# Latent attention followed by a top-2 mixture-of-experts feed-forward with shared expert

A Trainium2 kernel in raw Bass, and a series of changes to it. Each change is traced through the code, then its result is given.

The kernel handles 2048 tokens in four chunks of 512, and each chunk runs attention over eight head pairs and then 17 experts, one of them shared. The tensor engine projects, scores and multiplies into the eight PSUM banks, the scalar engine takes exponentials into the eight-slot ring `Pr` and cuts weights into high parts, and the vector engine makes low parts, maxima and norms. The gpsimd engine adds the probabilities of each head pair into one of two halves of `Pacc`, which `part_sums` reduces. SP streams raw expert weights through the two halves of `stage` and stores each chunk's `lnt`. Counting semaphores order all of this, and several are seeded by memsets at the start of the vector queue so that the first ring slots are free.

## The inputs

The reference program's inputs, by name, type and shape:

~~~text
L0_attn_x: float32 [1, 2048, 256]
L0_attn_wq: float32 [256, 3072]
L0_attn_wkv_a: float32 [256, 128]
L0_attn_wkv_b: float32 [64, 4096]
L0_attn_wo: float32 [2048, 256]
L0_attn_kv_norm_scale: float32 [64]
L0_ffn_gate_w: float32 [256, 16]
L0_ffn_expert_bias: float32 [16]
L0_ffn_shared_gate_w: float32 [256, 128]
L0_ffn_shared_up_w: float32 [256, 128]
L0_ffn_shared_down_w: float32 [128, 256]
L0_ffn_experts_gate_up: float32 [16, 256, 256]
L0_ffn_experts_down: float32 [16, 128, 256]
~~~

## The kernel

This version passes the check below. Parts that the changes do not touch are left out, as marked.

~~~python
from contextlib import ExitStack
import concourse.bass as bass
from concourse import mybir
F32 = mybir.dt.float32
F16 = mybir.dt.float16
BF16 = mybir.dt.bfloat16
U32 = mybir.dt.uint32
ALU = mybir.AluOpType
ACT = mybir.ActivationFunctionType
AX = mybir.AxisListType
P = 128
S, E = 2048, 256
NT = S // P
KE = E // P
H, NOPE, ROPE, VD, LORA = 16, 128, 64, 128, 64
QH = NOPE + ROPE
DK = LORA + ROPE
NP = H // 2
CQ = 512
NC = S // CQ
TC = CQ // P
NE, F = 16, 128
NX = NE + 1
SM_SCALE = float(QH) ** -0.5
LN_EPS, RMS_EPS = 1e-5, 1e-6
WS = 64.0
LAG = 2
ST_RING, MX_RING, P_RING = 4, 2, 8
NEG = -1e30
C_ID, C_COS, C_SIN = 0, P, P + NT * ROPE // 2
C_SEL = C_SIN + NT * ROPE
C_BLK = C_SEL + TC * P
C_IOTA = C_BLK + TC * P
C_END = C_IOTA + NE
def attention_moe(nc, x, wq, wkv_a, wkv_b, wo, kv_scale, gate_w, bias, sh_gate, sh_up, sh_down,
                  ex_gu, ex_down, c32_d, c16_d, out):
    with ExitStack() as ctx:
        def sb(name, shape, dt=F32):
            return ctx.enter_context(nc.sbuf_tensor(name, shape, dt))
        def sem(name):
            return ctx.enter_context(nc.semaphore(name))
# ... lines 42 to 49 left out
        WO = sb("WO", [P, NP, E])
# ... lines 51 to 75 left out
        A = sb("A", [P, 8192])
        B = sb("B", [P, 4096])
        C = sb("C", [P, 4096])
        D = sb("D", [P, 4608])
# ... lines 80 to 102 left out
        OT = C[:, :]
# ... lines 104 to 117 left out
        ps = ctx.enter_context(nc.psum_tensor("ps", [P, 8, 512], F32))
        BK_O, BK_M = 6, 7
        in_const, in_x, in_wa, in_wq, in_wkvb, in_wo = map(sem, (
            "in_const", "in_x", "in_wa", "in_wq", "in_wkvb", "in_wo"))
        stats_done, var_ready, std_ready = map(sem, ("stats_done", "var_ready", "std_ready"))
        xn_ready, xt_ready, xh_done, xl_done = map(sem, ("xn_ready", "xt_ready", "xh_done", "xl_done"))
        kva_ready, kva_done = map(sem, ("kva_ready", "kva_done"))
        kfin_ready, kt_ready, kh_done, kl_done = map(sem, ("kfin_ready", "kt_ready", "kh_done", "kl_done"))
        wt_ready, wt_done, wf_ready, wfh_done, wfl_done = map(sem, (
            "wt_ready", "wt_done", "wf_ready", "wfh_done", "wfl_done"))
        small_hi, small_lo, pe_hi, pe_lo = map(sem, ("small_hi", "small_lo", "pe_hi", "pe_lo"))
        dve_seq = sem("dve_seq")
        dm_zero = sem("dm_zero")
        q_ready, q_done, rope_mul, rope_done, qt_ready, qh_done, ql_done = map(sem, (
            "q_ready", "q_done", "rope_mul", "rope_done", "qt_ready", "qh_done", "ql_done"))
        mx_ready, mx_free, m_ready, mt_ready, d_ready = map(sem, (
            "mx_ready", "mx_free", "m_ready", "mt_ready", "d_ready"))
        st_ready, exp_done, pv_done, sum_done, l_done, o_free = map(sem, (
            "st_ready", "exp_done", "pv_done", "sum_done", "l_done", "o_free"))
        raw_gu_in = [sem(f"raw_gu_in_{r}") for r in range(2)]
        raw_dn_in = [sem(f"raw_dn_in_{r}") for r in range(2)]
        shared_in, raw_hi, raw_lo = map(sem, ("shared_in", "raw_hi", "raw_lo"))
        den_ready, rl_ready, t1_ready, on_ready, t2_ready, ont_ready, mo_ready, ysb_ready = map(sem, (
            "den_ready", "rl_ready", "t1_ready", "on_ready", "t2_ready", "ont_ready", "mo_ready", "ysb_ready"))
        xr_in, xn2_ready, xt2_ready, x2h_done, x2l_done = map(sem, (
            "xr_in", "xn2_ready", "xt2_ready", "x2h_done", "x2l_done"))
        log_ready, sig_ready, comb_ready = map(sem, ("log_ready", "sig_ready", "comb_ready"))
        gu_ready, silu_done, h_ready, ht_ready, hh_done, hl_done, dn_done, y_ready, y_done = map(sem, (
            "gu_ready", "silu_done", "h_ready", "ht_ready", "hh_done", "hl_done", "dn_done", "y_ready", "y_done"))
        out_ready, out_done = map(sem, ("out_ready", "out_done"))
        CR_EXP, CR_PV, CR_SUM, CR_MX, CR_L, CR_O, CR = ST_RING, P_RING, P_RING, MX_RING, 2, 1, 2
        def units(qc):
            return 2 * TC * (qc + 1)
        def first_unit(qc):
            return sum(NP * units(q) for q in range(qc))
        STEPS = 2 * NX
        x_tiles = x.rearrange("b (t p) e -> p (b t) e", p=P)
        out_tiles = out.rearrange("b (t p) e -> p (b t) e", p=P)
        gu_d = ex_gu.rearrange("e (k p) f -> e p k f", p=P)
        block = ctx.enter_context(nc.Block())
        @block.sync
        def _(sp):
            sp.dma_start(xs[:, 0:8, :], x_tiles[:, 0:8, :]).then_inc(in_x, 16)
            sp.dma_start(xs[:, 8:16, :], x_tiles[:, 8:16, :]).then_inc(in_x, 16)
            sp.dma_start(wq_raw, wq.rearrange("(k p) (h c) -> p k h c", p=P, c=QH)).then_inc(in_wq, 16)
            sp.dma_start(wo_raw, wo.rearrange("(h p) e -> p h e", p=P)).then_inc(in_wo, 16)
            def load_expert(e, r):
                sp.wait_ge(raw_lo, e + 1)
                sp.dma_start(stage[:, r, 0:KE * 2 * F].rearrange("p (k f) -> p k f", k=KE),
                             gu_d[e]).then_inc(raw_gu_in[r], 16)
                sp.dma_start(stage[:, r, KE * 2 * F:], ex_down[e]).then_inc(raw_dn_in[r], 16)
            sp.wait_ge(wf_ready, H)
            with sp.Fori(0, NE // 2) as i:
                for r in range(2):
                    load_expert(2 * i + r, r)
            sp.wait_ge(raw_lo, NE + 1)
            for k in range(KE):
                c = k * 2 * F
                sp.dma_start(stage[:, 0, c:c + F], sh_gate[k * P:(k + 1) * P, :]).then_inc(shared_in, 16)
                sp.dma_start(stage[:, 0, c + F:c + 2 * F], sh_up[k * P:(k + 1) * P, :]).then_inc(shared_in, 16)
            sp.dma_start(stage[:, 0, KE * 2 * F:], sh_down).then_inc(shared_in, 16)
            for qc in range(NC):
                sp.wait_ge(st_ready, first_unit(qc + 1))
                sp.dma_start(xr, x_tiles[:, qc * TC:(qc + 1) * TC, :]).then_inc(xr_in, 16)
                sp.wait_ge(out_ready, qc + 1)
                sp.dma_start(out_tiles[:, qc * TC:(qc + 1) * TC, :], lnt).then_inc(out_done, 16)
            sp.wait_ge(out_done, 16 * NC)
        @block.gpsimd
        def _(pool):
            def add_up(qc, p, half):
                KT = TC * (qc + 1)
                n0 = first_unit(qc) + p * units(qc)
                pool.wait_ge(l_done, qc * NP + p + 1)
                for kt in range(1, KT):
                    c0 = max(kt - TC * qc, 0) * P
                    for s in range(2):
                        n, i = n0 + 2 * kt + s, 2 * kt + s
                        pool.wait_ge(exp_done, CR_EXP + n + 1)
                        acc = Pacc[:, half, s, :]
                        if kt == 1:
                            ins = nc.gpsimd.tensor_tensor(acc[:, c0:], Pr[:, s, c0:], Pr[:, i, c0:], ALU.add)
                            if c0:
                                ins = nc.gpsimd.tensor_copy(acc[:, 0:c0], Pr[:, s, 0:c0])
                            ins.then_inc(sum_done, 1 + 2 * s)
                        else:
                            pool.wait_ge(sum_done, CR_SUM + n - 1)
                            nc.gpsimd.tensor_tensor(acc[:, c0:], acc[:, c0:], Pr[:, i % P_RING, c0:],
                                                    ALU.add).then_inc(sum_done, 1)
            for qc in range(NC):
                with pool.Fori(0, NP // 2) as i:
                    add_up(qc, 2 * i, 0)
                    add_up(qc, 2 * i + 1, 1)
        @block.scalar
        def _(act):
            act.dma_start(c32[:, :], c32_d).then_inc(in_const, 16)
            act.dma_start(c16[:, :], c16_d).then_inc(in_const, 16)
            act.dma_start(wsm[:, :, 0:DK], wkv_a.rearrange("(k p) c -> p k c", p=P)).then_inc(in_wa, 16)
            act.dma_start(wsm[:, :, DK:], gate_w.rearrange("(k p) c -> p k c", p=P)).then_inc(in_wa, 16)
            act.dma_start(kvs[:, :], kv_scale.rearrange("(a c) -> a c", a=1).broadcast_to([P, LORA])).then_inc(in_wa, 16)
            act.dma_start(biasb[:, :], bias.rearrange("(a c) -> a c", a=1).broadcast_to([P, NE])).then_inc(in_wa, 16)
            act.dma_start(wkvb_raw[0:LORA], wkv_b.rearrange("c (h n) -> c h n", h=H)).then_inc(in_wkvb, 16)
            def copy(dst, src, scale=1.0):
                return nc.scalar.activation(dst, src, ACT.Copy, scale=scale)
            act.wait_ge(in_wa, 64)
            copy(wsmh[:, :, :], wsm[:, :, :], WS).then_inc(small_hi, 1)
# ... lines 223 to 253 left out
            def scores_to_probs(qc, p):
                KT = TC * (qc + 1)
                n0 = first_unit(qc) + p * units(qc)
                for i in range(2 * KT):
                    n = n0 + i
                    c0 = max(i // 2 - TC * qc, 0) * P
                    act.wait_ge(st_ready, n + 1)
                    act.wait_ge(pv_done, n + 1)
                    act.wait_ge(sum_done, n + 1)
                    nc.scalar.activation(Pr[:, i % P_RING, c0:], ps[:, i % ST_RING, c0:], ACT.Exp,
                                         scale=SM_SCALE).then_inc(exp_done, 1)
                act.wait_ge(pv_done, CR_PV + n0 + 2 * KT)
                copy(OT[:, bass.ds(p * CQ, CQ)], ps[:, BK_O, :]).then_inc(o_free, 1)
                if qc == 0:
                    for r in range(2):
                        cut_expert(p, r)
            def cut_expert(p, r):
                e = 2 * p + r
                act.wait_ge(raw_gu_in[r], (p + 1) * 16)
                act.wait_ge(raw_dn_in[r], (p + 1) * 16)
                copy(WEh[:, e, :], stage[:, r, :], WS).then_inc(raw_hi, 1)
            for qc in range(NC):
                if qc == 0:
                    act.wait_ge(pe_lo, 1)
                    act.wait_ge(wfl_done, H)
                def q_out(tile, g):
                    n = qc * NT + tile * 4 + g
                    act.wait_ge(q_ready, n + 1)
                    copy(qs[:, g, :], ps[:, g % 2, :], 1 / WS).then_inc(q_done, 1)
                def q_high(tile, g):
                    n = qc * NT + tile * 4 + g
                    act.wait_ge(qt_ready, n + 1)
                    dst = QTh.rearrange("p (h q) -> p h q", h=H)[:, 4 * g:4 * g + 4, bass.ds(tile * P, P)]
                    copy(dst, ps[:, 2 + g % 2, :].rearrange("p (h q) -> p h q", h=4)).then_inc(qh_done, 1)
                q_out(0, 0)
                with act.Fori(0, TC - 1) as i:
                    for g in range(1, 5):
                        q_out(i + g // 4, g % 4)
                        q_high(i, g - 1)
                for g in range(1, 4):
                    q_out(TC - 1, g)
                    q_high(TC - 1, g - 1)
                q_high(TC - 1, 3)
                if qc:
                    act.wait_ge(out_done, 16 * qc)
                with act.Fori(0, NP) as p:
                    scores_to_probs(qc, p)
                if qc == 0:
                    act.wait_ge(shared_in, 80)
                    copy(WEh[:, NE, :], stage[:, 0, :], WS).then_inc(raw_hi, 1)
                for j in range(TC):
                    for b in range(2):
                        act.wait_ge(t2_ready, (qc * TC + j) * 2 + b + 1)
                        copy(OnT[:, j % 2, 4 * b:4 * b + 4, :],
                             ps[:, 2 + b, :].rearrange("p (n q) -> p n q", n=4)).then_inc(ont_ready, 1)
                    act.wait_ge(mo_ready, qc * TC + j + 1)
                    copy(ysb[:, j, :], ps[:, 4 + j % 2, 0:E]).then_inc(ysb_ready, 1)
                for r in range(2):
# ... lines 312 to 319 left out
                def silu(n, r):
                    act.wait_ge(gu_ready, n + 1)
                    act.wait_ge(h_ready, n + 1)
                    nc.scalar.activation(sg[:, r], ps[:, r, :].rearrange("p (t f) -> p t f", t=2)[:, :, 0:F],
                                         ACT.Silu, scale=1 / WS).then_inc(silu_done, 1)
                def h_high(n, r):
                    act.wait_ge(ht_ready, CR + n + 1)
                    act.wait_ge(dn_done, n + 1)
                    copy(hh[:, r, :], ps[:, 2 + r, 0:E]).then_inc(hh_done, 1)
# ... lines 329 to 345 left out
        def _(dve):
            steps = [0]
            def link(ins):
                steps[0] += 1
                ins.then_inc(dve_seq, 1)
                dve.wait_ge(dve_seq, steps[0])
            V = nc.vector
            V.memset(mxp[:, 0, 0, 0:1], 0.0).then_inc(exp_done, CR_EXP)
            V.memset(mxp[:, 0, 0, 1:2], 0.0).then_inc(pv_done, CR_PV)
            V.memset(mxp[:, 0, 0, 2:3], 0.0).then_inc(sum_done, CR_SUM)
            V.memset(mxp[:, 0, 0, 3:4], 0.0).then_inc(mx_free, CR_MX)
            V.memset(mxp[:, 0, 1, 0:1], 0.0).then_inc(l_done, CR_L)
            V.memset(mxp[:, 0, 1, 1:2], 0.0).then_inc(o_free, CR_O)
            V.memset(mxp[:, 0, 1, 2:3], 0.0).then_inc(raw_lo, 2)
            for i, two_slots in enumerate((q_done, ql_done, h_ready, ht_ready, hl_done, dn_done)):
                V.memset(mxp[:, 1, i // NC, i % NC:i % NC + 1], 0.0).then_inc(two_slots, CR)
            dve.wait_ge(small_hi, 1)
            V.scalar_tensor_tensor(out=wsml[:, :, :], in0=wsm[:, :, :], scalar=WS, in1=wsmh[:, :, :],
                                   op0=ALU.mult, op1=ALU.subtract).then_inc(small_lo, 1)
            roots = [0]
            def inv_std(n, eps, scale=1.0, src=None):
                src = mv[:, 0:n, 1] if src is None else src
                V.tensor_scalar(var[:, 0:n], src, scale, eps, ALU.mult, ALU.add).then_inc(var_ready, 1)
                roots[0] += 1
                dve.wait_ge(std_ready, roots[0])
                link(V.reciprocal(rstd[:, 0:n], std[:, 0:n]))
            def moments(src, n):
                for t in range(n):
                    ins = V.bn_stats(st6[:, t, :], src[:, t, :])
                link(ins)
                for t in range(n):
                    ins = V.bn_aggr(mv[:, t, :], st6[:, t, :])
                link(ins)
# ... lines 379 to 381 left out
            def normalise(t):
                if t >= 2:
                    dve.wait_ge(xt_ready, t - 1)
                V.tensor_scalar(xn[:, t % 2, :], xs[:, t, :], mv[:, t, 0:1], rstd[:, t:t + 1],
                                ALU.subtract, ALU.mult).then_inc(xn_ready, 1)
# ... lines 387 to 395 left out
            dve.wait_ge(kva_done, NT)
            dve.wait_ge(in_const, 32)
            lat, kpe = kv[:, :, 0:LORA], kv[:, :, LORA:DK]
            HR = ROPE // 2
# ... lines 400 to 407 left out
            link(V.tensor_tensor(kvtB[:, :, HR:], kpe[:, :, 0:HR], sinT[:, :, HR:], ALU.mult))
            V.tensor_tensor(kpe, kvtA, kvtB, ALU.add).then_inc(kfin_ready, 1)
            for g in range(NT // TC):
                dve.wait_ge(kh_done, g + 1)
# ... lines 412 to 422 left out
                    out=WQl[:, :, g * DK:g * DK + LORA],
                    in0=ps[:, 6 + g % 2, 0:128].rearrange("p (k c) -> p k c", k=KE), scalar=WS,
                    in1=WQh[:, :, g * DK:g * DK + LORA],
                    op0=ALU.mult, op1=ALU.subtract).then_inc(wfl_done, 1)
            dve.wait_ge(wf_ready, H)
            V.memset(D[:, 2048:3072], 0.0).then_inc(dm_zero, 1)
            dve.wait_ge(dm_zero, 1)
            def rotate(qc, tile, g):
                n = qc * NT + tile * 4 + g
                dve.wait_ge(q_done, CR + n + 1)
                if not isinstance(n, int) or n:
                    dve.wait_ge(rope_done, n)
                pe4 = qs[:, g, :].rearrange("p (h c) -> p h c", c=DK)[:, :, LORA:]
                t = qc * TC + tile
                cosr = cosT[:, t, :].unsqueeze(1).broadcast_to([P, 4, HR])
                sinl = sinT[:, t, 0:HR].unsqueeze(1).broadcast_to([P, 4, HR])
                sinr = sinT[:, t, HR:].unsqueeze(1).broadcast_to([P, 4, HR])
                V.tensor_tensor(ropA[:, :, 0:HR], pe4[:, :, 0:HR], cosr, ALU.mult)
                V.tensor_tensor(ropA[:, :, HR:], pe4[:, :, HR:], cosr, ALU.mult)
                V.tensor_tensor(ropB[:, :, 0:HR], pe4[:, :, HR:], sinl, ALU.mult)
                V.tensor_tensor(ropB[:, :, HR:], pe4[:, :, 0:HR], sinr, ALU.mult).then_inc(rope_mul, 1)
                dve.wait_ge(rope_mul, n + 1)
                V.tensor_tensor(pe4, ropA, ropB, ALU.add).then_inc(rope_done, 1)
            def q_low(qc, tile, g):
                n = qc * NT + tile * 4 + g
                dve.wait_ge(qh_done, n + 1)
                dst = [t.rearrange("p (h q) -> p h q", h=H)[:, 4 * g:4 * g + 4, bass.ds(tile * P, P)]
                       for t in (QTh, QTl)]
                V.tensor_tensor(dst[1], ps[:, 2 + g % 2, :].rearrange("p (h q) -> p h q", h=4), dst[0],
                                ALU.subtract).then_inc(ql_done, 1)
            def maxima(qc, p):
                U = units(qc)
                n0 = first_unit(qc) + p * U
                def subtrahend(s):
                    k = (qc * NP + p) * 2 + s
                    dve.wait_ge(mt_ready, k + 1)
                    rows = ps[0:TC, BK_M, s * P:(s + 1) * P].unsqueeze(1).broadcast_to([TC, TC, P])
                    V.tensor_tensor(Dm[0:TC, p % 2, s, :].rearrange("p (j q) -> p j q", j=TC), rows, negblk,
                                    ALU.mult).then_inc(d_ready, 1)
                def row_max(s):
                    dve.wait_ge(mx_free, CR_MX + n0 + (s + 1) * U // 2)
                    V.tensor_reduce(mrow[:, s, :], mxp[:, s, :, 0:qc + 1], AX.X, ALU.max).then_inc(m_ready, 1)
# ... lines 465 to 476 left out
            def part_sums(qc, p):
                dve.wait_ge(sum_done, CR_SUM + first_unit(qc) + (p + 1) * units(qc))
                V.tensor_reduce(Lp[:, bass.ds(2 * p, 2), :],
                                Pacc[:, p % 2].rearrange("p s (b c) -> p s b c", c=32),
                                AX.X, ALU.add, apply_transpose=True).then_inc(l_done, 1)
            def cut_expert(p, r):
                e = 2 * p + r
                dve.wait_ge(raw_hi, e + 1)
                V.scalar_tensor_tensor(out=WEl[:, e, :], in0=stage[:, r, :], scalar=WS, in1=WEh[:, e, :],
                                       op0=ALU.mult, op1=ALU.subtract).then_inc(raw_lo, 1)
            for qc in range(NC):
                rotate(qc, 0, 0)
# ... lines 489 to 504 left out
                if qc == 0:
                    for r in range(2):
                        cut_expert(NP - 1, r)
                    dve.wait_ge(raw_hi, NX)
                    V.scalar_tensor_tensor(out=WEl[:, NE, :], in0=stage[:, 0, :], scalar=WS, in1=WEh[:, NE, :],
                                           op0=ALU.mult, op1=ALU.subtract).then_inc(raw_lo, 1)
                dve.wait_ge(den_ready, qc + 1)
                link(V.reciprocal(rL[:, :, :].rearrange("p h j -> p (h j)"), ps[:, BK_M, 0:H * TC]))
# ... lines 513 to 521 left out
                def layer_norm(src, dst, done=None):
                    moments(src, TC)
                    inv_std(TC, LN_EPS)
                    for j in range(TC):
                        ins = V.tensor_scalar(dst[:, j, :], src[:, j, :], mv[:, j, 0:1], rstd[:, j:j + 1],
                                              ALU.subtract, ALU.mult)
                    if done is None:
                        link(ins)
                    else:
                        ins.then_inc(done, 1)
# ... lines 532 to 548 left out
                link(V.tensor_copy(idxf[:, :, :], idx8[:, :, :]))
                iota4 = iota.unsqueeze(1).broadcast_to([P, TC, NE])
                V.tensor_tensor(pick[:, 0], iota4, idxf[:, :, 0:1].broadcast_to([P, TC, NE]), ALU.is_equal)
                link(V.tensor_tensor(pick[:, 1], iota4, idxf[:, :, 1:2].broadcast_to([P, TC, NE]), ALU.is_equal))
                link(V.tensor_tensor(pick[:, 0], pick[:, 0], pick[:, 1], ALU.add))
                link(V.tensor_tensor(pick[:, 0], pick[:, 0], sig[:, :, :], ALU.mult))
                link(V.tensor_reduce(rsum[:, 0, :], pick[:, 0], AX.X, ALU.add))
                link(V.tensor_scalar(rsum[:, 0, :], rsum[:, 0, :], 1e-20, None, ALU.add))
                link(V.reciprocal(rsum[:, 1, :], rsum[:, 0, :]))
                V.memset(comb[:, :, NE:NX], 1 / WS)
                V.scalar_tensor_tensor(out=comb[:, :, 0:NE], in0=pick[:, 0], scalar=1 / WS,
                                       in1=rsum[:, 1, :].unsqueeze(2).broadcast_to([P, TC, NE]),
                                       op0=ALU.mult, op1=ALU.mult).then_inc(comb_ready, 1)
                dve.wait_ge(comb_ready, qc + 1)
                def product(n, r, e):
                    dve.wait_ge(silu_done, n + 1)
                    dve.wait_ge(ht_ready, n + 1)
                    for t in range(2):
                        ins = V.scalar_tensor_tensor(
                            out=hx[:, r, t, :], in0=ps[:, r, 256 * t + F:256 * t + 2 * F],
                            scalar=comb[:, 2 * r + t, bass.ds(e, 1)], in1=sg[:, r, t, :],
                            op0=ALU.mult, op1=ALU.mult)
                    ins.then_inc(h_ready, 1)
                def h_low(n, r):
                    dve.wait_ge(hh_done, n + 1)
                    V.tensor_tensor(hl[:, r, :], ps[:, 2 + r, 0:E], hh[:, r, :], ALU.subtract).then_inc(hl_done, 1)
                n0 = qc * STEPS
                product(n0, 0, 0)
                product(n0 + 1, 1, 0)
                h_low(n0, 0)
                with dve.Fori(1, NX) as e:
                    product(n0 + 2 * e, 0, e)
                    h_low(n0 + 2 * e - 1, 1)
# ... lines 582 to 585 left out
                layer_norm(ysb, lnt)
                V.tensor_tensor(lnt, lnt, x1, ALU.add).then_inc(out_ready, 1)
        @block.tensor
        def _(pe):
            T = nc.tensor
            def three(dst, ah, al, bh, bl, first=True, last=True):
                T.matmul(dst, ah, bh, start=first, stop=False)
                T.matmul(dst, ah, bl, start=False, stop=False)
                return T.matmul(dst, al, bh, start=False, stop=last)
            pe.wait_ge(in_const, 32)
            pe.wait_ge(small_lo, 1)
            for t in range(NT + 1):
# ... lines 598 to 638 left out
                    b, w, o = 6 + g % 2, wT[:, g % 2, :], LORA * (g % 2)
                    for k in range(KE):
                        T.matmul(ps[:, b, k * LORA:(k + 1) * LORA], w[:, k * P:(k + 1) * P],
                                 w[:, 256:256 + LORA], start=True, stop=True)
                    T.matmul(ps[o:o + LORA, b, 128:384], w[:, 256 + LORA:384], wo_raw[:, g, :],
                             start=True, stop=True).then_inc(wf_ready, 1)
            for qc in range(NC):
                def project(tile, g):
                    n = qc * NT + tile * 4 + g
                    pe.wait_ge(q_done, n + 1)
                    tok = bass.ds((qc * TC + tile) * P, P)
                    for k in range(KE):
                        cols = slice(g * 512, (g + 1) * 512)
                        ins = three(ps[:, g % 2, :], xnTh[:, k, tok], xnTl[:, k, tok],
                                    WQh[:, k, cols], WQl[:, k, cols], k == 0, k == KE - 1)
                    ins.then_inc(q_ready, 1)
                def turn(tile, g):
                    n = qc * NT + tile * 4 + g
                    pe.wait_ge(rope_done, n + 1)
                    pe.wait_ge(ql_done, n + 1)
                    for h in range(4):
                        ins = T.transpose(ps[:, 2 + g % 2, h * P:(h + 1) * P], qs[:, g, h * P:(h + 1) * P], ident)
                    ins.then_inc(qt_ready, 1)
                if qc == 0:
                    pe.wait_ge(kl_done, NT // TC)
                    pe.wait_ge(pe_lo, 1)
                    pe.wait_ge(wfl_done, H)
                else:
                    pe.wait_ge(y_done, 2 * qc)
                project(0, 0)
                with pe.Fori(0, TC - 1) as i:
                    for g in range(1, 5):
                        project(i + g // 4, g % 4)
# ... lines 672 to 676 left out
                KT, U = TC * (qc + 1), units(qc)
                def max_unit(p, j):
                    s, i4, kc = j // (U // 2), j % (U // 2) // (qc + 1), j % (qc + 1)
                    w = CQ if kc < qc else P * (i4 + 1)
                    b = 4 + j % MX_RING
                    pe.wait_ge(mx_free, first_unit(qc) + p * U + j + 1)
                    ins = T.matmul(ps[:, b, 0:w], QTh[:, bass.ds((2 * p + s) * CQ + i4 * P, P)],
                                   KTh[:, kc * CQ:kc * CQ + w], start=True, stop=(kc < qc))
                    if kc == qc:
                        ins = T.matmul(ps[:, b, w - P:w], identb, mask_qk, start=False, stop=True)
                    ins.then_inc(mx_ready, 1)
                def turn_max(p, s):
                    k = (qc * NP + p) * 2 + s
                    pe.wait_ge(m_ready, k + 1)
                    if qc or s or not isinstance(p, int) or p:
                        pe.wait_ge(d_ready, k)
                    T.transpose(ps[0:TC, BK_M, s * P:(s + 1) * P], mrow[:, s, :], ident).then_inc(mt_ready, 1)
                def score_unit(p, i):
# ... lines 695 to 700 left out
                    if i < 2:
                        pe.wait_ge(d_ready, (qc * NP + p) * 2 + s + 1)
                    pe.wait_ge(exp_done, first_unit(qc) + p * U + i + 1)
                    three(dst, KTh[:, keys], KTl[:, keys], QTh[:, q], QTl[:, q], True, False)
# ... lines 705 to 708 left out
                def values(p, kt):
                    c0 = max(kt - TC * qc, 0) * P
                    if kt == 0:
                        pe.wait_ge(o_free, qc * NP + p + 1)
                    for s in range(2):
                        i = 2 * kt + s
                        pe.wait_ge(exp_done, CR_EXP + first_unit(qc) + p * U + i + 1)
                        T.matmul(ps[LORA * s:LORA * (s + 1), BK_O, c0:], kv[:, kt, 0:LORA],
                                 Pr[:, i % P_RING, c0:], start=(kt == 0), stop=(kt == KT - 1)).then_inc(pv_done, 1)
                def pair(p, ahead):
                    j, turned = 0, False
# ... lines 720 to 734 left out
                    for kt in range(KT - LAG, KT):
                        values(p, kt)
                pe.wait_ge(ql_done, CR + (qc + 1) * NT)
                for j in range(U):
                    max_unit(0, j)
# ... lines 740 to 744 left out
                pair(NP - 1, False)
                pe.wait_ge(l_done, CR_L + (qc + 1) * NP)
                parts = Lp[:, :, :].rearrange("p h (j b) -> p h j b", b=4)
                for b in range(4):
                    ins = T.matmul(ps[:, BK_M, 0:H * TC], selL[:, b, :], parts[:, :, :, b],
                                   start=(b == 0), stop=(b == 3))
                ins.then_inc(den_ready, 1)
                pe.wait_ge(o_free, CR_O + (qc + 1) * NP)
                def turn_out(j):
                    for b in range(2):
                        if j:
                            pe.wait_ge(on_ready, (qc * TC + j - 1) * 2 + b + 1)
                        for n in range(4):
                            o = (4 * b + n) * CQ + j * P
                            ins = T.transpose(ps[:, b, n * P:(n + 1) * P], OT[:, o:o + P], ident)
                        ins.then_inc(t1_ready, 1)
                turn_out(0)
                for j in range(TC):
# ... lines 763 to 775 left out
                    for n in range(NP):
                        ins = T.matmul(ps[:, 4 + j % 2, 0:E], OnT[:, j % 2, n, :], WO[:, n, :],
                                       start=(n == 0), stop=(n == NP - 1))
                    ins.then_inc(mo_ready, 1)
                pe.wait_ge(xn2_ready, qc + 1)
# ... lines 781 to 783 left out
                    ins.then_inc(xt2_ready, 1)
                pe.wait_ge(x2l_done, (qc + 1) * KE)
                for j in range(TC):
                    for k in range(KE):
                        tok = slice(j * P, (j + 1) * P)
                        ins = three(ps[:, 6, j * NE:(j + 1) * NE], xn2h[:, k, tok], xn2l[:, k, tok],
                                    wsmh[:, k, DK:], wsml[:, k, DK:], k == 0, k == KE - 1)
                ins.then_inc(log_ready, 1)
                def gate_up(n, r, e):
                    pe.wait_ge(h_ready, n + 1)
                    for t in range(2):
                        tok = slice((2 * r + t) * P, (2 * r + t + 1) * P)
                        for k in range(KE):
                            w = slice(k * 2 * F, (k + 1) * 2 * F)
                            ins = three(ps[:, r, 256 * t:256 * (t + 1)], xn2h[:, k, tok], xn2l[:, k, tok],
                                        WEh[:, e, w], WEl[:, e, w], k == 0, k == KE - 1)
                    ins.then_inc(gu_ready, 1)
                def turn_h(n, r):
                    pe.wait_ge(h_ready, CR + n + 1)
                    pe.wait_ge(hl_done, n + 1)
                    for t in range(2):
                        ins = T.transpose(ps[:, 2 + r, t * P:(t + 1) * P], hx[:, r, t, :], ident)
                    ins.then_inc(ht_ready, 1)
                def down(n, r, e):
                    pe.wait_ge(hl_done, CR + n + 1)
                    w = slice(KE * 2 * F, KE * 2 * F + E)
                    for t in range(2):
                        dst = ps[:, 4 + r, t * E:(t + 1) * E]
                        tok = slice(t * P, (t + 1) * P)
                        T.matmul(dst, hh[:, r, tok], WEh[:, e, w], start=False, stop=False)
                        T.matmul(dst, hh[:, r, tok], WEl[:, e, w], start=False, stop=False)
                        ins = T.matmul(dst, hl[:, r, tok], WEh[:, e, w], start=False, stop=False)
                    ins.then_inc(dn_done, 1)
                pe.wait_ge(ysb_ready, (qc + 1) * TC)
                pe.wait_ge(raw_lo, 2 + NX)
                for b in range(2):
                    T.matmul(ps[:, 4 + b, :], zerob, c16[:, 0:512], start=True, stop=False)
                n0 = qc * STEPS
                gate_up(n0, 0, 0)
                gate_up(n0 + 1, 1, 0)
                turn_h(n0, 0)
                with pe.Fori(1, NX) as e:
                    gate_up(n0 + 2 * e, 0, e)
                    turn_h(n0 + 2 * e - 1, 1)
                    down(n0 + 2 * e - 2, 0, e - 1)
                    gate_up(n0 + 2 * e + 1, 1, e)
                    turn_h(n0 + 2 * e, 0)
                    down(n0 + 2 * e - 1, 1, e - 1)
                turn_h(n0 + STEPS - 1, 1)
                down(n0 + STEPS - 2, 0, NE)
                down(n0 + STEPS - 1, 1, NE)
                for b in range(2):
                    ins = T.matmul(ps[:, 4 + b, :], zerob, c16[:, 0:512], start=False, stop=True)
                ins.then_inc(y_ready, 1)
def constants():
    import ml_dtypes
    import numpy as np
    c = np.zeros((P, C_END), np.float32)
    c[:, C_ID:C_ID + P] = np.eye(P)
    pos = np.arange(S, dtype=np.float32)
    inv = np.float32(1.0) / np.float32(10000.0) ** (np.arange(0, ROPE, 2, dtype=np.float32) / np.float32(ROPE))
    ang = pos[:, None] * inv.astype(np.float32)
    cos, sin = np.cos(ang).astype(np.float32), np.sin(ang).astype(np.float32)
    c[:, C_COS:C_SIN] = cos.reshape(NT, P, ROPE // 2).transpose(1, 0, 2).reshape(P, -1)
    c[:, C_SIN:C_SEL] = np.concatenate([-sin, sin], 1).reshape(NT, P, ROPE).transpose(1, 0, 2).reshape(P, -1)
    sel = np.zeros((P, TC, P), np.float32)
    for b in range(TC):
        for a in range(4):
            sel[32 * a + np.arange(32), b, 32 * b + np.arange(32)] = 1
    c[:, C_SEL:C_BLK] = sel.reshape(P, -1)
    blk = np.zeros((P, TC, P), np.float32)
    for j in range(TC):
        blk[j, j] = -1
    c[:, C_BLK:C_IOTA] = blk.reshape(P, -1)
    c[:, C_IOTA:C_END] = np.arange(NE)
    row, col = np.arange(P)[:, None], np.arange(P)[None]
    ones4 = np.broadcast_to(row < TC, (P, P))
    b16 = np.concatenate([row == col, (col > row) * NEG, (col < row) * NEG, ones4, np.zeros((P, P))], 1)
    return c, b16.astype(ml_dtypes.bfloat16)
_INS = ['L0_attn_x', 'L0_attn_wq', 'L0_attn_wkv_a', 'L0_attn_wkv_b', 'L0_attn_wo', 'L0_attn_kv_norm_scale',
        'L0_ffn_gate_w', 'L0_ffn_expert_bias', 'L0_ffn_shared_gate_w', 'L0_ffn_shared_up_w',
        'L0_ffn_shared_down_w', 'L0_ffn_experts_gate_up', 'L0_ffn_experts_down']
def kernel(**inputs):
    import numpy as _np
    import concourse.bacc as _bacc
    from concourse import mybir as _mybir
    from concourse.bass_utils import run_bass_kernel_spmd as _run
    nc = _bacc.Bacc("TRN2", target_bir_lowering=False, num_devices=1)
    arrays, args = {}, []
    given = {name: _np.ascontiguousarray(inputs[name]) for name in _INS}
    given["table_f32"], given["table_bf16"] = constants()
    for name, a in given.items():
        arrays[f"in_{name}"] = a
        args.append(nc.dram_tensor(f"in_{name}", a.shape, _mybir.dt.from_np(a.dtype), kind="ExternalInput").ap())
    args.append(nc.dram_tensor("out_0", (1, S, E), F32, kind="ExternalOutput").ap())
# ... lines 879 to 882 left out
~~~

## The check

Each version is built for the chip and then run in the instruction-level simulator with its race detector on. The run must end, and the outputs must be finite and agree with the reference within bounds. A version can fail by a data race (a PSUM bank conflict among them), a semaphore race, a deadlock, NaN or inf, wrong values, a read of memory that it has not written, or a refusal by the build. The simulator fills memory that was never written with NaN and refuses most reads of bytes that still belong to an earlier tile.

## Change 1, to the kernel above

~~~diff
--- before.py
+++ after.py
@@ -134,9 +134,7 @@
             "mx_ready", "mx_free", "m_ready", "mt_ready", "d_ready"))
         st_ready, exp_done, pv_done, sum_done, l_done, o_free = map(sem, (
             "st_ready", "exp_done", "pv_done", "sum_done", "l_done", "o_free"))
-        raw_gu_in = [sem(f"raw_gu_in_{r}") for r in range(2)]
-        raw_dn_in = [sem(f"raw_dn_in_{r}") for r in range(2)]
-        shared_in, raw_hi, raw_lo = map(sem, ("shared_in", "raw_hi", "raw_lo"))
+        raw_in, raw_hi, raw_lo = map(sem, ("raw_in", "raw_hi", "raw_lo"))
         den_ready, rl_ready, t1_ready, on_ready, t2_ready, ont_ready, mo_ready, ysb_ready = map(sem, (
             "den_ready", "rl_ready", "t1_ready", "on_ready", "t2_ready", "ont_ready", "mo_ready", "ysb_ready"))
         xr_in, xn2_ready, xt2_ready, x2h_done, x2l_done = map(sem, (
@@ -161,21 +159,20 @@
             sp.dma_start(xs[:, 8:16, :], x_tiles[:, 8:16, :]).then_inc(in_x, 16)
             sp.dma_start(wq_raw, wq.rearrange("(k p) (h c) -> p k h c", p=P, c=QH)).then_inc(in_wq, 16)
             sp.dma_start(wo_raw, wo.rearrange("(h p) e -> p h e", p=P)).then_inc(in_wo, 16)
-            def load_expert(e, r):
+            def load_expert(e):
                 sp.wait_ge(raw_lo, e + 1)
-                sp.dma_start(stage[:, r, 0:KE * 2 * F].rearrange("p (k f) -> p k f", k=KE),
-                             gu_d[e]).then_inc(raw_gu_in[r], 16)
-                sp.dma_start(stage[:, r, KE * 2 * F:], ex_down[e]).then_inc(raw_dn_in[r], 16)
+                sp.dma_start(stage[:, e % 2, 0:KE * 2 * F].rearrange("p (k f) -> p k f", k=KE),
+                             gu_d[e]).then_inc(raw_in, 16)
+                sp.dma_start(stage[:, e % 2, KE * 2 * F:], ex_down[e]).then_inc(raw_in, 16)
             sp.wait_ge(wf_ready, H)
-            with sp.Fori(0, NE // 2) as i:
-                for r in range(2):
-                    load_expert(2 * i + r, r)
+            with sp.Fori(0, NE) as e:
+                load_expert(e)
             sp.wait_ge(raw_lo, NE + 1)
             for k in range(KE):
                 c = k * 2 * F
-                sp.dma_start(stage[:, 0, c:c + F], sh_gate[k * P:(k + 1) * P, :]).then_inc(shared_in, 16)
-                sp.dma_start(stage[:, 0, c + F:c + 2 * F], sh_up[k * P:(k + 1) * P, :]).then_inc(shared_in, 16)
-            sp.dma_start(stage[:, 0, KE * 2 * F:], sh_down).then_inc(shared_in, 16)
+                sp.dma_start(stage[:, 0, c:c + F], sh_gate[k * P:(k + 1) * P, :]).then_inc(raw_in, 16)
+                sp.dma_start(stage[:, 0, c + F:c + 2 * F], sh_up[k * P:(k + 1) * P, :]).then_inc(raw_in, 16)
+            sp.dma_start(stage[:, 0, KE * 2 * F:], sh_down).then_inc(raw_in, 16)
             for qc in range(NC):
                 sp.wait_ge(st_ready, first_unit(qc + 1))
                 sp.dma_start(xr, x_tiles[:, qc * TC:(qc + 1) * TC, :]).then_inc(xr_in, 16)
@@ -184,7 +181,7 @@
             sp.wait_ge(out_done, 16 * NC)
         @block.gpsimd
         def _(pool):
-            def add_up(qc, p, half):
+            def add_up(qc, p):
                 KT = TC * (qc + 1)
                 n0 = first_unit(qc) + p * units(qc)
                 pool.wait_ge(l_done, qc * NP + p + 1)
@@ -193,20 +190,19 @@
                     for s in range(2):
                         n, i = n0 + 2 * kt + s, 2 * kt + s
                         pool.wait_ge(exp_done, CR_EXP + n + 1)
-                        acc = Pacc[:, half, s, :]
+                        acc = Pacc[:, p % 2, s, :]
                         if kt == 1:
-                            ins = nc.gpsimd.tensor_tensor(acc[:, c0:], Pr[:, s, c0:], Pr[:, i, c0:], ALU.add)
                             if c0:
-                                ins = nc.gpsimd.tensor_copy(acc[:, 0:c0], Pr[:, s, 0:c0])
-                            ins.then_inc(sum_done, 1 + 2 * s)
+                                nc.gpsimd.tensor_copy(acc[:, 0:c0], Pr[:, s, 0:c0])
+                            nc.gpsimd.tensor_tensor(acc[:, c0:], Pr[:, s, c0:], Pr[:, i, c0:],
+                                                    ALU.add).then_inc(sum_done, 1 + 2 * s)
                         else:
                             pool.wait_ge(sum_done, CR_SUM + n - 1)
                             nc.gpsimd.tensor_tensor(acc[:, c0:], acc[:, c0:], Pr[:, i % P_RING, c0:],
                                                     ALU.add).then_inc(sum_done, 1)
             for qc in range(NC):
-                with pool.Fori(0, NP // 2) as i:
-                    add_up(qc, 2 * i, 0)
-                    add_up(qc, 2 * i + 1, 1)
+                with pool.Fori(0, NP) as p:
+                    add_up(qc, p)
         @block.scalar
         def _(act):
             act.dma_start(c32[:, :], c32_d).then_inc(in_const, 16)
@@ -269,8 +265,7 @@
                         cut_expert(p, r)
             def cut_expert(p, r):
                 e = 2 * p + r
-                act.wait_ge(raw_gu_in[r], (p + 1) * 16)
-                act.wait_ge(raw_dn_in[r], (p + 1) * 16)
+                act.wait_ge(raw_in, (e + 1) * 32)
                 copy(WEh[:, e, :], stage[:, r, :], WS).then_inc(raw_hi, 1)
             for qc in range(NC):
                 if qc == 0:
@@ -294,12 +289,10 @@
                     q_out(TC - 1, g)
                     q_high(TC - 1, g - 1)
                 q_high(TC - 1, 3)
-                if qc:
-                    act.wait_ge(out_done, 16 * qc)
                 with act.Fori(0, NP) as p:
                     scores_to_probs(qc, p)
                 if qc == 0:
-                    act.wait_ge(shared_in, 80)
+                    act.wait_ge(raw_in, NE * 32 + 80)
                     copy(WEh[:, NE, :], stage[:, 0, :], WS).then_inc(raw_hi, 1)
                 for j in range(TC):
                     for b in range(2):
~~~

The change counts all expert and shared loads on one semaphore `raw_in`, drops the scalar engine's `out_done` wait, and rewrites `add_up` with a register-indexed `Pacc` half and its copy first. Two things are to be checked: whether `raw_in` reaching `(e + 1) * 32` means that expert `e`'s bytes are in `stage`, and whether `lnt`'s store is ordered before later writes to its bytes without that wait.

Expert `e`'s two loads are issued after `sp.wait_ge(raw_lo, e + 1)`, and `V.memset(mxp[:, 0, 1, 2:3], 0.0).then_inc(raw_lo, 2)` seeds that semaphore with 2. Experts 0 and 1 pass on the seed alone, so four loads worth 16 increments each can be in flight on `raw_in` together. `act.wait_ge(raw_in, (e + 1) * 32)` asks for 32 at expert 0. The Trainium skill, page "DMA: Bandwidth & Descriptors", spreads a 128-partition load over 16 engines that finish independently, each adding 1. Eight engines through with all four loads give 8 × 4 = 32 while the other eight have landed nothing. `copy(WEh[:, e, :], stage[:, r, :], WS)` then reads bytes that have not arrived.

SP's store reads `lnt` and increments `out_done`. The deleted `act.wait_ge(out_done, 16 * qc)` held chunk `qc`'s `Exp` writes behind it, while `sp.wait_ge(out_done, 16 * NC)` holds only SP, after the last chunk. If those writes share bytes with `lnt`, which the lines left out settle, that is a second fault, but it starts at `qc = 1`; the `raw_in` wait is met first, at `qc == 0`.

Verdict: it fails with a semaphore race.

Result: the version failed with a semaphore race.

~~~text
SemaphoreRace: Activation (I-9909) waits for semaphore $148 raw_in >= 32, which can be met by SP (I-79) (incremented it to 16), SP (I-90) (incremented it to 32) and also by SP (I-79) (incremented it to 48), SP (I-90) (incremented it to 64): on hardware the wait may pass after either.
~~~

## Change 2, to the kernel above

~~~diff
--- before.py
+++ after.py
@@ -210,7 +210,7 @@
         @block.scalar
         def _(act):
             act.dma_start(c32[:, :], c32_d).then_inc(in_const, 16)
-            act.dma_start(c16[:, :], c16_d).then_inc(in_const, 16)
+            act.dma_start(c16[:, :], c16_d.bitcast(BF16)).then_inc(in_const, 16)
             act.dma_start(wsm[:, :, 0:DK], wkv_a.rearrange("(k p) c -> p k c", p=P)).then_inc(in_wa, 16)
             act.dma_start(wsm[:, :, DK:], gate_w.rearrange("(k p) c -> p k c", p=P)).then_inc(in_wa, 16)
             act.dma_start(kvs[:, :], kv_scale.rearrange("(a c) -> a c", a=1).broadcast_to([P, LORA])).then_inc(in_wa, 16)
@@ -836,7 +836,6 @@
                     ins = T.matmul(ps[:, 4 + b, :], zerob, c16[:, 0:512], start=False, stop=True)
                 ins.then_inc(y_ready, 1)
 def constants():
-    import ml_dtypes
     import numpy as np
     c = np.zeros((P, C_END), np.float32)
     c[:, C_ID:C_ID + P] = np.eye(P)
@@ -859,7 +858,7 @@
     row, col = np.arange(P)[:, None], np.arange(P)[None]
     ones4 = np.broadcast_to(row < TC, (P, P))
     b16 = np.concatenate([row == col, (col > row) * NEG, (col < row) * NEG, ones4, np.zeros((P, P))], 1)
-    return c, b16.astype(ml_dtypes.bfloat16)
+    return c, (b16.astype(np.float32).view(np.uint32) >> 16).astype(np.uint16)
 _INS = ['L0_attn_x', 'L0_attn_wq', 'L0_attn_wkv_a', 'L0_attn_wkv_b', 'L0_attn_wo', 'L0_attn_kv_norm_scale',
         'L0_ffn_gate_w', 'L0_ffn_expert_bias', 'L0_ffn_shared_gate_w', 'L0_ffn_shared_up_w',
         'L0_ffn_shared_down_w', 'L0_ffn_experts_gate_up', 'L0_ffn_experts_down']
~~~

The change builds the 16-bit table as `uint16` by keeping the upper half of each float32 word, and loads it through `c16_d.bitcast(BF16)`. Two things are to be checked: whether the kept bits of 1, 0 and `NEG` are bfloat16 values that serve the identity, masks and ones, and whether the bitcast view matches `c16` in shape and dtype so that the DMA moves bytes without a cast.

`b16` becomes float32 before its words are shifted right by 16. 1.0 is `0x3F800000` and keeps `0x3F80`, bfloat16 1.0; 0.0 keeps `0x0000`. Where a comparison is false, `(col > row) * NEG` is -0.0 and keeps `0x8000`, whose addition changes no score. `NEG` is `0xF149F2CA` and keeps `0xF149`, which is -(1 + 73/128) × 2^99, about -9.95e29; rounding would give `0xF14A`. Times `SM_SCALE`, about 0.072, such a score still has exponential 0. Identity, ones and zeros are exact, and the masks still mask.

Five [128, 128] blocks make a [128, 640] `uint16` array, and `_mybir.dt.from_np(a.dtype)` declares the DRAM tensor so. `bitcast(BF16)` puts a 2-byte element for a 2-byte element, so shape, steps and bytes stay. The kernel's own load moved a bfloat16 table of this shape into `c16` from the scalar queue, and the Trainium skill, page "DMA: Bandwidth & Descriptors", allows casts only from GpSimd, so `c16` is bfloat16. Source and destination agree, and the DMA copies bits.

Verdict: it passes the check.

Result: the version passed the check.

## Change 3, to the kernel above

~~~diff
--- before.py
+++ after.py
@@ -195,10 +195,10 @@
                         pool.wait_ge(exp_done, CR_EXP + n + 1)
                         acc = Pacc[:, half, s, :]
                         if kt == 1:
-                            ins = nc.gpsimd.tensor_tensor(acc[:, c0:], Pr[:, s, c0:], Pr[:, i, c0:], ALU.add)
                             if c0:
-                                ins = nc.gpsimd.tensor_copy(acc[:, 0:c0], Pr[:, s, 0:c0])
-                            ins.then_inc(sum_done, 1 + 2 * s)
+                                nc.gpsimd.tensor_copy(acc[:, 0:c0], Pr[:, s, 0:c0])
+                            nc.gpsimd.tensor_tensor(acc[:, c0:], Pr[:, s, c0:], Pr[:, i, c0:],
+                                                    ALU.add).then_inc(sum_done, 1 + 2 * s)
                         else:
                             pool.wait_ge(sum_done, CR_SUM + n - 1)
                             nc.gpsimd.tensor_tensor(acc[:, c0:], acc[:, c0:], Pr[:, i % P_RING, c0:],
~~~

The change reorders the `kt == 1` step of `add_up`, so that the optional `tensor_copy` comes first and the `tensor_tensor` add always carries the `sum_done` increment. Two things are to be checked: whether that `sum_done` increment implies that the copy has finished reading `Pr[:, s, 0:c0]`, and whether both pieces of `acc` are written before later adds and `part_sums` read them.

At `kt == 1`, `c0` is 128 for `qc = 0` and 0 afterwards, so the copy exists only in chunk 0. It reads `Pr[:, s, 0:128]`, and the add behind it carries `1 + 2 * s`. The Trainium skill, page "GPSIMD Engine Reference", has each core start an instruction after finishing its share of the one before, and an instruction complete when all eight cores are done. The add's increment therefore covers the copy's reads. The scalar engine rewrites slot 0 for the next pair at `n = n0 + 8`, waiting for `sum_done` at `n0 + 9`, which is the seed 8 plus `n0` plus this 1. Slot 1 needs `n0 + 10`, reached only with the 3 for `s = 1`.

The copy writes `acc` columns 0 to 127 and the add columns 128 to 511, which are disjoint. At `kt = 2`, `c0` is 256, and `pool.wait_ge(sum_done, CR_SUM + n - 1)` asks for `8 + n0 + 3` or more, reached only when both `kt = 1` adds are complete. `part_sums` waits for `8 + n0 + 8`, counted by the last add, behind the copy on every core. Both pieces are written before they are read.

Verdict: it passes the check.

Result: the version passed the check.

## Change 4, on top of change 3

~~~diff
--- before.py
+++ after.py
@@ -184,7 +184,7 @@
             sp.wait_ge(out_done, 16 * NC)
         @block.gpsimd
         def _(pool):
-            def add_up(qc, p, half):
+            def add_up(qc, p):
                 KT = TC * (qc + 1)
                 n0 = first_unit(qc) + p * units(qc)
                 pool.wait_ge(l_done, qc * NP + p + 1)
@@ -193,7 +193,7 @@
                     for s in range(2):
                         n, i = n0 + 2 * kt + s, 2 * kt + s
                         pool.wait_ge(exp_done, CR_EXP + n + 1)
-                        acc = Pacc[:, half, s, :]
+                        acc = Pacc[:, p % 2, s, :]
                         if kt == 1:
                             if c0:
                                 nc.gpsimd.tensor_copy(acc[:, 0:c0], Pr[:, s, 0:c0])
@@ -204,9 +204,8 @@
                             nc.gpsimd.tensor_tensor(acc[:, c0:], acc[:, c0:], Pr[:, i % P_RING, c0:],
                                                     ALU.add).then_inc(sum_done, 1)
             for qc in range(NC):
-                with pool.Fori(0, NP // 2) as i:
-                    add_up(qc, 2 * i, 0)
-                    add_up(qc, 2 * i + 1, 1)
+                with pool.Fori(0, NP) as p:
+                    add_up(qc, p)
         @block.scalar
         def _(act):
             act.dma_start(c32[:, :], c32_d).then_inc(in_const, 16)
~~~

The change replaces the two-per-iteration gpsimd loop by one `add_up` per iteration over `NP`, and picks the `Pacc` half by `p % 2` from the loop register instead of a constant. Two things are to be checked: whether `Pacc[:, p % 2, s, :]` addresses the same half that `part_sums` reads for that `p`, and whether the waits on `l_done`, `exp_done` and `sum_done` keep their values for every `p`.

The version it starts from called `add_up(qc, 2 * i, 0)` and `add_up(qc, 2 * i + 1, 1)`, so even pairs used half 0 and odd pairs half 1. Now `p` runs 0 to 7 in one loop and `Pacc[:, p % 2, s, :]` picks half 0 for 0, 2, 4, 6 and half 1 for 1, 3, 5, 7. `part_sums` reads `Pacc[:, p % 2]` for its own `p`, so writer and reader of a pair name the same half.

`n0` is `first_unit(qc) + p * units(qc)` in both forms, so each pair keeps its `exp_done` and `sum_done` values. A pair adds 1 + 3 at `kt == 1` and 2 for each of the `KT - 2` later steps, together `2 * KT`, which is `units(qc)`; `part_sums` waits for `(p + 1) * units(qc)` above the base. `pool.wait_ge(l_done, qc * NP + p + 1)`, with the seed of 2, demands that pair `p - 2`, the half's last user, has been reduced. `NP` is 8, an even number, so the alternation carries across chunks: pair 0 waits for the previous chunk's pair 6, also half 0.

Verdict: it passes the check.

Result: the version passed the check.
